# A change to a kernel

A Trainium2 kernel in Tile for eight cores. Each change is traced through the code before it is run; then its result is given, and at the end why.

## The inputs

From the reference program:

~~~python
kernel_name = 'mk_decoder_preln_d1_seqx_r4_80fc40'
~~~

The reference program's inputs, by name, type and shape, before any split over the cores:

~~~text
x: bfloat16 [8, 256, 512]
ctx_512: bfloat16 [8, 256, 128]
L0_attn_Wq: bfloat16 [512, 512]
L0_attn_Wkv: bfloat16 [512, 256]
L0_attn_Wo: bfloat16 [512, 512]
L0_attn_bo: bfloat16 [512]
L0_ffn_gate_w: bfloat16 [32, 512]
L0_ffn_gate_bias: bfloat16 [32]
L0_ffn_w1: bfloat16 [32, 512, 256]
L0_ffn_w2: bfloat16 [32, 256, 512]
L0_ffn_w3: bfloat16 [32, 512, 256]
L0_ffn_shared_gate: bfloat16 [512, 512]
L0_ffn_shared_up: bfloat16 [512, 512]
L0_ffn_shared_down: bfloat16 [512, 512]
~~~

## The kernel

This version passes the check below. Parts that the changes do not touch are left out, as marked.

~~~python
from contextlib import ExitStack
import ml_dtypes
import numpy as np
import concourse.bass as bass
from concourse import mybir
from concourse.libnrt import ArmIdentity
from concourse.replica_groups import crosses_d2d, dma_engine_bitmask_d2d
F32 = mybir.dt.float32
F16 = mybir.dt.float16
BF = mybir.dt.bfloat16
I32 = mybir.dt.int32
AF = mybir.ActivationFunctionType
ALU = mybir.AluOpType
AX = mybir.AxisListType
ET = mybir.EngineType
ALL8 = [list(range(8))]
MESH = ("core_a", "core_b", "hbm")
EPS = 1e-5
WARM = 36
MAXREC = 5000.0
ALLGOOD = int(np.float32(128 * 100).view(np.int32))
UN = [(0, 0), (0, 1), (1, 0), (1, 1)]
PREV = {5: (0, 0), 6: (0, 1), 7: (0, 2), 10: (0, 3), 13: (1, 0), 15: (1, 1)}
LOGIT = {9: (0, 0), 11: (0, 1), 12: (0, 2), 14: (0, 3)}
def input_shard_spec():
    return {
        "x": (MESH, None, None),
        "ctx_512": (MESH, None, None),
        "L0_ffn_w1": (MESH, None, None),
        "L0_ffn_w2": (MESH, None, None),
        "L0_ffn_w3": (MESH, None, None),
    }
# ... lines 33 to 45 left out
def _masked_distance():
    p = np.arange(128)[:, None, None]
    q = p + 128 * np.arange(2)[None, :, None]
    k = (64 + (64 + np.arange(192)) % 192)[None, None, :]
    d = np.abs(q - k)
    return np.where(d <= 64, -1e9, -d).astype(np.float32).reshape(128, -1)
def _const16():
# ... lines 53 to 55 left out
    iota256 = np.tile(np.concatenate([2 * p, 2 * p + 1])[None, :], (128, 1))
    c = np.arange(16)[None, :]
    tok = 2 * p[:, None] + 256 * (c // 2) + c % 2 - 2047
    iota16 = np.tile(np.arange(16)[None, :], (128, 1))
    iota8 = np.tile(np.arange(8)[None, :] - 64, (128, 1))
# ... lines 61 to 71 left out
def kernel(tc, ins, outs):
# ... lines 73 to 77 left out
    cf_np = np.concatenate([np.eye(128), np.tile(1e-30 * np.arange(1, 33)[None, :], (128, 1)),
                            np.tile((2.0 ** -0.5) ** np.arange(1, 17)[None, :], (128, 1)),
                            np.tile(2048.0 - 128.0 * (np.arange(16) // 2) - 1024.0 * (np.arange(16) % 2), (128, 1))], 1).astype(np.float32)
# ... lines 81 to 86 left out
    dxa = nc.dram_tensor("x3_all", [8, 128, 2, 512], F16)
    dob = nc.dram_tensor("slots_all", [2049, 256], BF)
    with tc.sbuf_pool(name="sb", bufs=1) as sb, tc.sbuf_pool(name="wk", bufs=2) as wk, \
# ... lines 90 to 92 left out
        def S(shape, dt, name, pool=sb, **kw):
            return pool.tile(shape, dt, name=name, **kw)
        def P1(dt=F32, shape=None):
            ncnt[0] += 1
            return ps.tile(shape or [128, 512], dt, name=f"s1_{ncnt[0]}", tag="s1", bufs=4)
        def P2(dt=F32, shape=None):
            ncnt[0] += 1
            return ps2.tile(shape or [128, 2, 512], dt, name=f"s2_{ncnt[0]}", tag="s2", bufs=2)
        mm = nc.tensor.matmul
        V, A, G = nc.vector, nc.scalar, nc.gpsimd
# ... lines 103 to 149 left out
        def cc(i):
            return c16[:, offs[i][0]:offs[i][1]]
# ... lines 152 to 170 left out
        def rstd_of(var, n, name):
            ve = S([128, n], F32, name + "_ve")
            V.tensor_scalar(out=ve[:], in0=var, scalar1=EPS, scalar2=None, op0=ALU.add)
            r = S([128, n], F32, name + "_r")
            G.tensor_tensor(out=r[:], in0=ve[:], in1=neghalf[:, 0:n], op=ALU.pow)
            return r
        def warm(n, wide=True):
            w = P1()
            if not wide:
                for _ in range(n):
                    mm(w[:, 0:128], lhsT=one16[:], rhs=one16[:], start=True, stop=True)
                return
            for _ in range(n // 4):
                mm(w[:], lhsT=one16[:], rhs=one16[:].unsqueeze(1).to_broadcast([128, 4, 128]), start=True, stop=True)
            for _ in range(n % 4):
                mm(w[:, 0:128], lhsT=one16[:], rhs=one16[:], start=True, stop=True)
        LV = slice(64, 256)
# ... lines 188 to 223 left out
        def kproj(h):
            kp = P1(F32, [128, 2, 256])
            for g in range(2):
                for k in range(4):
                    mm(kp[:, g, 0:192], lhsT=wkr[:, k, 2 * h + g].rearrange("p r d -> p (r d)"), rhs=xT[:, k, LV], start=k == 0, stop=k == 3)
            return kp
        def kcopy(h, kp):
            V.tensor_copy(out=kT[:, 2 * h:2 * h + 2, 0:128], in_=kp[:, :, 64:192])
            V.tensor_copy(out=kT[:, 2 * h:2 * h + 2, 128:256], in_=kp[:, :, 0:128])
        def qproj(h):
            qp = P1()
            for g in range(2):
                for k in range(4):
                    mm(qp[:, g * 256:g * 256 + 192], lhsT=wq[:, k, (2 * h + g) * 128:(2 * h + g + 1) * 128], rhs=xT[:, k, LV],
                       start=k == 0, stop=k == 3)
            return qp
        def qscale(h, qp):
            V.tensor_tensor(out=qT[:, 2 * h:2 * h + 2, LV], in0=qp[:].rearrange("p (g n) -> p g n", g=2)[:, :, 0:192],
                            in1=bc2[:, :, LV].to_broadcast([128, 2, 192]), op=ALU.mult)
# ... lines 243 to 256 left out
        on = S([128, 2, 512], F16, "on", tag="t2b")
# ... lines 258 to 265 left out
        before = S([128, 8], BF, "before")
# ... lines 267 to 283 left out
        def sa_mask(gp, jp):
            pe = pts[gp, jp]
            V.tensor_tensor(out=pe[:], in0=pe[:], in1=ali[:, gp, jp], op=ALU.mult)
        tks = {}
        def ctx_keys(h):
            tk = tks[h] = P1(BF, [128, 4, 256])
            for gg in range(4):
                g = 4 * h + gg
                for kc in range(2):
                    nc.tensor.transpose(tk[:, gg, kc * 128:(kc + 1) * 128], ctxr[:, kc, g].rearrange("p r d -> p (r d)"), idb[:])
# ... lines 294 to 299 left out
        def av(a, gp):
            o = avo[a, gp] = P1(F32, [128, 8, 33])
            for gl in range(2):
                g = 2 * gp + gl
                if a == 0:
                    for c in range(2):
                        mm(o[0:64, gl * 4:gl * 4 + 4, :], lhsT=one16[:, 0:64],
                           rhs=va[:, c, g, :].unsqueeze(1).to_broadcast([128, 4, 33]), start=c == 0, stop=c == 1)
                for j in range(4):
                    pe = pts[gp, j // 2]
                    for s, pp in (((0, hi),), ((1, lo), (2, hi)))[a]:
                        mm(o[pp, gl * 4 + j, :], lhsT=pe[:, j % 2, gl, s, :], rhs=va[:, s + 1, g, :], start=True, stop=True)
        def av_out(a, gp):
            o = avo[a, gp]
            r = rec1[:, a, gp * 8:gp * 8 + 8]
            V.reciprocal(out=r, in_=o[:, :, 32])
            V.tensor_tensor(out=on[:, a, gp * 256:(gp + 1) * 256].rearrange("p (h d) -> p h d", d=32),
                            in0=o[:, :, 0:32], in1=r.unsqueeze(2).to_broadcast([128, 8, 32]), op=ALU.mult)
        wps, q2ps = {}, {}
        def proj_x(a, alloc=P1):
            wp = wps[a] = alloc()
            mm(wp[:], lhsT=idb[:], rhs=x_sb[:, a, :], start=True, stop=False)
            mm(wp[:], lhsT=one16[:], rhs=bo[:], start=False, stop=False)
        def proj_t(a):
            tp = P1(F16, [128, 4, 128])
            for k in range(4):
                nc.tensor.transpose(tp[:, k, :], on[:, a, k * 128:(k + 1) * 128], id16e[:])
            return lambda eng: eng(out=oT[:, a], in_=tp[:])
        def proj_w(a, ks=range(4)):
            for k in ks:
                mm(wps[a][:], lhsT=oT[:, a, k, :], rhs=wo[:, k, :], start=False, stop=k == 3)
# ... lines 331 to 360 left out
        def ln2_lo(a, h):
            cs = slice(256 * h, 256 * h + 256)
            hs = slice(16 * h, 16 * h + 16)
            V.tensor_tensor(out=hl[:, a, hs, 1, :], in0=qn[:, a, cs].rearrange("p (h d) -> p h d", d=16), in1=hl[:, a, hs, 0, :],
                            op=ALU.subtract)
        def q2(a, h, copy=V.tensor_copy):
            tq = P1(F16, [128, 4, 128])
            for i in range(4):
                g = 4 * h + i
                nc.tensor.transpose(tq[:, i, :], hl[:, a, 4 * g:4 * g + 4].rearrange("p h t d -> p (h t d)"), id16e[:])
            copy(out=q2T[:, a, 4 * h:4 * h + 4], in_=tq[:])
# ... lines 372 to 383 left out
        def gate_consts():
            tg = P1(BF, [128, 4, 32])
            for k in range(4):
                nc.tensor.transpose(tg[:, k, :], gw[:, k * 128:(k + 1) * 128], idb[0:32, 0:32])
            V.tensor_copy(out=gwT[:], in_=tg[:])
            V.tensor_scalar(out=gwF[:], in0=gwT[:], scalar1=0.5, scalar2=None, op0=ALU.mult)
            V.tensor_scalar(out=gbf[:], in0=gb16[:], scalar1=0.5, scalar2=None, op0=ALU.add)
        def gate_sums():
            tc_ = P1(F32, [128, 32])
            for k in range(4):
                mm(tc_[:], lhsT=one16[:], rhs=gwT[:, k, :], start=k == 0, stop=k == 3)
            V.tensor_scalar(out=csg[:], in0=tc_[:], scalar1=0.5, scalar2=None, op0=ALU.mult)
# ... lines 396 to 409 left out
        def avs(u):
            a, gp, jp = u // 8, (u % 8) // 2, u % 2
            if jp == 0:
                avps[a, gp] = P1(F32, [128, 2, 4, 17])
            t = avps[a, gp]
            for gl in range(2):
                for jj in range(2):
                    for kc in range(2):
                        mm(t[:, gl, 2 * jp + jj, :], lhsT=sps[u][:, jj, gl, kc, :], rhs=vc[:, kc, 2 * gp + gl, :],
                           start=kc == 0, stop=kc == 1)
        def fin(a, gp):
            t = avps[a, gp]
            r = rec2[:, a, 8 * gp:8 * gp + 8]
            V.reciprocal(out=r, in_=t[:, :, :, 16].rearrange("p g h -> p (g h)"))
            tmp = S([128, 8, 16], F32, "xtmp", wk)
            V.tensor_tensor(out=tmp[:], in0=t[:, :, :, 0:16].rearrange("p g h d -> p (g h) d"),
                            in1=r.unsqueeze(2).to_broadcast([128, 8, 16]), op=ALU.mult)
            sl = slice(gp * 128, gp * 128 + 128)
            V.tensor_tensor(out=x2[:, a, sl], in0=tmp[:].rearrange("p h d -> p (h d)"), in1=x1[:, a, sl], op=ALU.add)
            V.bn_stats(out=st3[:, a, gp, :], in_=x2[:, a, sl])
        def xtr(a, gp, copy=V.tensor_copy):
            tx = P1(F32, [128, 128])
            nc.tensor.transpose(tx[:], x2[:, a, gp * 128:gp * 128 + 128], idf)
            copy(out=x2T[:, a, gp], in_=tx[:])
        def logits(a, gp):
            if gp == 0:
                lgs[a] = P1(F32, [128, 32])
            mm(lgs[a][:], lhsT=x2T[:, a, gp, :], rhs=gwF[:, gp, :], start=gp == 0, stop=gp == 3)
        def stats3(a):
            V.bn_aggr(out=mv3[:, a, :], in_=st3[:, a])
            r3s[a] = rstd_of(mv3[:, a, 1:2], 1, f"ln3{a}")
        def nm3(a):
            nm = r3s["nm"] = S([128, 1], F32, "nm3")
            V.scalar_tensor_tensor(out=nm[:], in0=mv3[:, a, 0:1], scalar=-1.0, in1=r3s[a][:], op0=ALU.mult, op1=ALU.mult)
        def norm3(a, x3h=x3h):
            if a == 0:
                V.tensor_scalar(out=x3h[:, a, :], in0=x2[:, a, :], scalar1=mv3[:, a, 0:1], scalar2=r3s[a][:, 0:1],
                                op0=ALU.subtract, op1=ALU.mult)
            else:
                A.activation(out=x3h[:, a, :], in_=x2[:, a, :], func=AF.Identity, scale=r3s[a][:, 0:1], bias=r3s["nm"][:, 0:1])
        def htr(a):
            tp = P1(F16, [128, 4, 128])
            for k in range(4):
                nc.tensor.transpose(tp[:, k, :], x3h[:, a, k * 128:(k + 1) * 128], id16e[:])
            A.copy(out=hT[:, :, a * 128:(a + 1) * 128], in_=tp[:])
        gsc = {}
        def gate_a(a):
            u, t = S([128, 32], F32, f"gu{a}"), S([128, 32], F32, f"gth{a}")
            V.scalar_tensor_tensor(out=u[:], in0=csg[:], scalar=mv3[:, a, 0:1], in1=lgs[a][:], op0=ALU.mult, op1=ALU.subtract)
            A.activation(out=t[:], in_=u[:], func=AF.Tanh, scale=r3s[a][:, 0:1])
            e, rd = S([128, 32], F32, f"gex{a}"), S([128, 1], F32, f"grd{a}")
            V.tensor_scalar(out=rd[:], in0=r3s[a][:], scalar1=2.0, scalar2=None, op0=ALU.mult)
            A.activation(out=e[:], in_=u[:], func=AF.Exp, scale=rd[:, 0:1])
            gsc[a] = e, t
        def gate_w(a):
            e = gsc[a][0]
            yield V.tensor_scalar(out=e[:], in0=e[:], scalar1=1.0, scalar2=None, op0=ALU.add)
            yield V.reciprocal(out=scr[:, a, :], in_=e[:])
        gts = {}
        def run(*steps):
            steps = list(steps)
            while steps:
                for st in list(steps):
                    try:
                        next(st)
                    except StopIteration:
                        steps.remove(st)
        def gate_bc(a):
            scb, gs = S([128, 32], F32, f"gscb{a}"), gss[a]
            g8, gt = S([128, 4, 8], F32, f"g8{a}"), S([128, 8], F32, f"gt{a}")
            gts[a] = scb, gt
            yield V.scalar_tensor_tensor(out=scb[:], in0=gsc[a][1][:], scalar=-0.5, in1=gbf[:], op0=ALU.mult, op1=ALU.add)
            for i in range(4):
                yield V.max(out=g8[:, i, :], in_=scb[:, i * 8:i * 8 + 8])
            yield V.tensor_tensor(out=gs[:, 0:4], in0=g8[:, :, 0], in1=g8[:, :, 1], op=ALU.add)
            yield V.max(out=gt[:], in_=gs[:])
        def gate_d(a, mk=mk):
            (scb, gt), gs = gts[a], gss[a]
            sel, tv = S([128, 32], F32, f"gsel{a}"), S([128, 8], F32, f"gtv{a}")
            yield V.scalar_tensor_tensor(out=sel[:].rearrange("p (g e) -> p g e", e=8), in0=gs[:, 0:4].unsqueeze(2).to_broadcast([128, 4, 8]),
                                         scalar=gt[:, 1:2], in1=scb[:].rearrange("p (g e) -> p g e", e=8), op0=ALU.is_ge, op1=ALU.mult)
            yield V.tensor_tensor(out=sel[:], in0=sel[:], in1=cte, op=ALU.subtract)
            yield V.max(out=tv[:], in_=sel[:])
            yield V.tensor_scalar(out=mk[:, a, :], in0=sel[:], scalar1=tv[:, 3:4], scalar2=None, op0=ALU.is_ge)
# ... lines 494 to 623 left out
        av(1, 1)
        av_out(1, 0)
        ln2_stats(0)
        av_out(1, 1)
        proj_x(1)
        warm(8)
        ot1 = proj_t(1)
        ln2_q(0, 0)
        ln2_lo(0, 0)
        ln2_q(0, 1)
        ot1(A.copy)
        gate_sums()
        warm(14, False)
        q2(0, 0)
        warm(8, False)
        scores(0)
        scores(1)
        ln2_lo(0, 1)
        proj_w(1)
        q2(0, 1)
        scores(2)
        avs(0)
        ln2_stats(1)
        scores(3)
        ln2_q(1, 0)
        ln2_q(1, 1)
        avs(1)
        ln2_lo(1, 0)
        ln2_lo(1, 1)
        x2T = S([128, 2, 4, 128], F32, "x2T", tag="t4e2")
        gss = []
        for a in range(2):
            t = S([128, 8], F32, f"gs{a}")
            V.memset(t[:], -3e38)
            gss.append(t)
        for u in range(2, 16):
            if u + 2 < 16:
                scores(u + 2)
            a, gp = u // 8, (u % 8) // 2
            if u in PREV:
                xtr(*PREV[u], copy=A.copy if u == 15 else V.tensor_copy)
            if u == 4:
                q2(1, 0)
            if u == 8:
                q2(1, 1)
            if u in LOGIT:
                logits(*LOGIT[u])
            avs(u)
            if u < 14:
                warm(4 if u < 5 else 3)
            if u == 2:
                fin(0, 0)
            if u == 4:
                fin(0, 1)
            if u % 2 == 1 and u > 3:
                fin(a, gp)
            if u == 9:
                stats3(0)
            if u == 11:
                norm3(0)
        def shared_mm(dst, w, c, fs=range(4)):
            for f in fs:
                for k in range(4):
                    mm(dst[:, f, c * 128:(c + 1) * 128], lhsT=w[:, k, f * 128:(f + 1) * 128], rhs=hT[:, k, c * 128:(c + 1) * 128],
                       start=k == 0, stop=k == 3)
        def shared_sig(c):
            cs = slice(c * 128, (c + 1) * 128)
            A.activation(out=th[:, :, cs], in_=sg[:, :, cs], func=AF.Tanh, scale=0.5)
            A.copy(out=sgc[:, c], in_=sg[:, :, cs])
        def shared_su(c):
            A.activation(out=suc[:, c], in_=su[:, :, c * 128:(c + 1) * 128], func=AF.Copy, scale=0.5)
        def shared_p(c):
            V.scalar_tensor_tensor(out=th[:, :, c * 128:(c + 1) * 128], in0=th[:, :, c * 128:(c + 1) * 128], scalar=1.0, in1=sgc[:, c],
                                   op0=ALU.add, op1=ALU.mult)
        def shared_h(c):
            V.tensor_tensor(out=sT[:, :, c * 128:(c + 1) * 128], in0=th[:, :, c * 128:(c + 1) * 128], in1=suc[:, c], op=ALU.mult)
        xtr(1, 2, A.copy)
        logits(1, 0)
        logits(1, 1)
        xtr(1, 3, A.copy)
        logits(1, 2)
        stats3(1)
        gate_a(0)
        g0 = gate_bc(0)
        good = S([128, 100], F16, "good")
        V.tensor_scalar(out=good[:], in0=chk[:], scalar1=MAXREC, scalar2=None, op0=ALU.is_le)
        logits(1, 3)
        gate_a(1)
        nm3(1)
        for _ in range(5):
            next(g0)
        gps = P1(F32, [1, 100])
        mm(gps[:], lhsT=one16[:, 0:1], rhs=good[:], start=True, stop=True)
        warm(17, False)
        gjunk, gsum = S([1, 100], F32, "gjunk"), S([1, 1], F32, "gsum")
        A.activation(out=gjunk[:], in_=gps[:], func=AF.Copy, accum_out=gsum[:])
        norm3(1)
        def rest0():
            yield from g0
            yield from gate_d(0)
        run(gate_bc(1), rest0())
        run(gate_d(1))
        run(gate_w(0), gate_w(1))
        main.enter_context(tc.manual_schedule(engines={ET.Pool}))
        flag = nc.values_load(gsum[:].bitcast(I32), engines=(ET.Pool, ET.Activation, ET.PE, ET.DVE, ET.SP),
                              skip_runtime_bounds_check_because="only compared")
        with tc.If(flag != ALLGOOD, preferred_fallthrough_block=False):
            exact()
        am = S([128, 8, 2, 32], BF, "am")
        aw = S([128, 8, 2, 32], F16, "aw")
        routing = ExitStack()
        c2 = routing.enter_context(tc.collective(replica_groups=ALL8, shared_outs=[am[:], dxa[:], aw[:]], sems=3, stream="m"))
        c2.remote_dma_broadcast_einops(am[:], mk[:], remote_sem=c2.sems[0], repeat="R p a e -> S p R a e")
        c2.remote_dma_broadcast_einops(dxa[:], x3h[:], remote_sem=c2.sems[1], repeat="R p a f -> S R p a f")
        c2.wait_inc(c2.sems[0], 16, acquire=[am[:]])
        sg, su = P2(F32, [128, 4, 256]), P2(F32, [128, 4, 256])
        hT = S([128, 4, 256], F16, "hT", tag="t2a")
        th = S([128, 4, 256], BF, "th", tag="t4f")
        sT = S([128, 4, 256], BF, "sT", tag="t2d")
        wgt = S([128, 2, 32], F32, "wgt")
        ws = S([128, 2], F32, "ws")
        htr(0)
        htr(1)
        shared_mm(sg, wsg, 0, (0, 1, 2))
        sgc, suc = S([128, 2, 4, 128], BF, "sgc", tag="t4b"), S([128, 2, 4, 128], BF, "suc", tag="t4c")
        mo = S([128, 16, 4], BF, "mo")
        V.tensor_copy(out=mo[:], in_=am[:].rearrange("p r a e -> p (r a) e")[:, :, bass.ds(pidv * 4, 4)])
        V.tensor_tensor(out=wgt[:], in0=scr[:], in1=mk[:], op=ALU.mult)
        V.tensor_reduce(out=ws[:], in_=wgt[:], axis=AX.X, op=ALU.add)
        V.tensor_scalar(out=ws[:], in0=ws[:], scalar1=1e-20, scalar2=0.5, op0=ALU.add, op1=ALU.mult)
        V.reciprocal(out=ws[:], in_=ws[:])
        wg16 = S([128, 2, 32], F16, "wg16")
        V.tensor_tensor(out=wg16[:], in0=wgt[:], in1=ws[:].unsqueeze(2).to_broadcast([128, 2, 32]), op=ALU.mult)
        pe_ps = P1(F32, [128, 16, 4])
        mm(pe_ps[:], lhsT=tri, rhs=mo[:], start=True, stop=False)
        for c in range(15):
            mm(pe_ps[:, c + 1:16, :], lhsT=one16[:], rhs=mo[:, c:c + 1, :].to_broadcast([128, 15 - c, 4]),
               start=False, stop=c == 14)
        shared_mm(sg, wsg, 0, (3,))
        shared_sig(0)
        warm(2)
        halves = (slice(0, 256), slice(256, 512))
        parts = [(c, cols) for cols in halves for c in range(2)]
        accs = {}
        def acc_of(i):
            if i in accs:
                return False
            accs[i] = P1() if i < 2 else bank()
            return True
        dps = {}
        def down(c, fs=range(4)):
            if c not in dps:
                dps[c] = P1()
            for f in fs:
                mm(dps[c][:], lhsT=sT[:, f, c * 128:(c + 1) * 128], rhs=wsd[:, f, :], start=f == 0, stop=f == 3)
        def down_add(c):
            V.tensor_tensor(out=x2[:, c, :], in0=x2[:, c, :], in1=dps[c][:], op=ALU.add)
        shared_mm(su, wsu, 0)
        shared_su(0)
        shared_mm(sg, wsg, 1, (0, 1))
        posi = S([128, 16, 4], I32, "posi")
        V.scalar_tensor_tensor(out=posi[:], in0=mo[:], scalar=-1024.0, in1=pe_ps[:], op0=ALU.mult, op1=ALU.add)
        plo, phi = S([128, 16, 4], I32, "plo"), S([128, 16, 4], I32, "phi")
        V.tensor_scalar(out=phi[:], in0=posi[:], scalar1=4, scalar2=None, op0=ALU.arith_shift_right)
        V.tensor_scalar(out=plo[:], in0=posi[:], scalar1=15, scalar2=None, op0=ALU.bitwise_and)
        oa = S([128, 16, 4, 16], F16, "oa", tag="t2e")
        obt = S([128, 16, 4, 8], F16, "obt")
        obv = S([128, 2, 16, 32], F16, "obv")
        V.tensor_tensor(out=obt[:], in0=phi[:].unsqueeze(3).to_broadcast([128, 16, 4, 8]),
                        in1=iota8.unsqueeze(1).unsqueeze(1).to_broadcast([128, 16, 4, 8]), op=ALU.is_equal)
        ip = P1(F32, [128, 64])
        for q in range(2):
            cs = slice(8 * q, 8 * q + 8)
            G.tensor_tensor(out=obv[:, 0, cs], in0=obt[:, cs].rearrange("p c e j -> p c (e j)"),
                            in1=tokid[:, cs].unsqueeze(2).to_broadcast([128, 8, 32]), op=ALU.mult)
            V.tensor_tensor(out=oa[:, cs], in0=plo[:, cs].unsqueeze(3).to_broadcast([128, 8, 4, 16]),
                            in1=iota16.unsqueeze(1).unsqueeze(1).to_broadcast([128, 8, 4, 16]), op=ALU.is_equal)
        c2.remote_dma_broadcast_einops(aw[:], wg16[:], remote_sem=c2.sems[2], repeat="R p a e -> S p R a e")
        c2.wait_inc(c2.sems[1], 16, acquire=[dxa[:]])
        c2.wait_inc(c2.sems[2], 16, acquire=[aw[:]])
        routing.close()
        def slots(t):
            for c in range(16):
                mm(ip[0:64, 32 * t:32 * t + 32], lhsT=oa[:, c].rearrange("p e r -> p (e r)"), rhs=obv[:, t, c, :],
                   start=c == 0, stop=c == 15)
        def slots_im(t):
            im = S([64, 32], F16, f"im{t}")
            V.tensor_tensor(out=im[:], in0=ip[0:64, 32 * t:32 * t + 32], in1=bdiag[0:64, :], op=ALU.mult)
            return im
        def slots_mm(im):
            ip2 = P1(F32, [128, 4, 8])
            mm(ip2[:], lhsT=rsel[0:64, :], rhs=im[:], start=True, stop=True)
            return ip2
        def slots_sum(t, ip2):
            isel = S([128, 4, 8], F32, f"isel{t}")
            V.tensor_tensor(out=isel[:], in0=ip2[:], in1=dsel.unsqueeze(1).to_broadcast([128, 4, 8]), op=ALU.mult)
            V.tensor_reduce(out=isum[:, 4 * t:4 * t + 4], in_=isel[:], axis=AX.X, op=ALU.add)
        shared_p(0)
        isum = S([128, 8], F32, "isum")
        slots(0)
        slots_sum(0, slots_mm(slots_im(0)))
        shared_mm(sg, wsg, 1, (2, 3))
        shared_sig(1)
        shared_mm(su, wsu, 1)
        shared_su(1)
        gidx = S([128, 4], I32, "gidx")
        V.tensor_scalar(out=gidx[:], in0=isum[:, 0:4], scalar1=2047.0, scalar2=None, op0=ALU.add)
        xg = [S([128, 512], F16, f"xg{e}") for e in range(4)]
        for e in range(4):
            G.indirect_dma_start(out=xg[e][:], out_offset=None, in_=dxa[:].rearrange("r p a f -> (r p a) f"),
                                 in_offset=bass.IndirectOffsetOnAxis(ap=gidx[:, e:e + 1], axis=0))
        own = P1(F32, [128, 2, 32])
        mm(own[:], lhsT=tri, rhs=mk[:], start=True, stop=False)
        mm(own[:, 1, :], lhsT=one16[:], rhs=mk[:, 0, :], start=False, stop=False)
        for r in range(8):
            for a in range(2):
                mm(own[:], lhsT=before[:, r:r + 1].to_broadcast([128, 128]), rhs=am[:, r, a, :].unsqueeze(1).to_broadcast([128, 2, 32]),
                   start=False, stop=r == 7 and a == 1)
        own_v = own[:].rearrange("p a (r e) -> p a r e", e=4)[:, :, :, 0:2]
        key, kin = S([128, 2, 8, 2], F32, "key"), S([128, 2, 8, 2], F32, "kin")
        shared_h(0)
        shared_p(1)
        shared_h(1)
        down(0)
        down(1, (0, 1))
        V.scalar_tensor_tensor(out=kin[:], in0=own_v, scalar=128.0, in1=mk[:].rearrange("p a (r e) -> p a r e", e=4)[:, :, :, 0:2],
                               op0=ALU.is_lt, op1=ALU.mult)
        V.tensor_tensor(out=key[:], in0=rowk.rearrange("p (r e) -> p r e", e=2).unsqueeze(1).to_broadcast([128, 2, 8, 2]), in1=own_v,
                        op=ALU.subtract)
        wo_ = S([128, 16, 4], F16, "wo_")
        V.tensor_copy(out=wo_[:], in_=aw[:].rearrange("p r a e -> p (r a) e")[:, :, bass.ds(pidv * 4, 4)])
        V.tensor_tensor(out=obv[:, 1].rearrange("p c (e j) -> p c e j", j=8), in0=obt[:],
                        in1=wo_[:].unsqueeze(3).to_broadcast([128, 16, 4, 8]), op=ALU.mult)
        gall = S([128, 8, 4], F32, "gall")
        with tc.collective(replica_groups=ALL8, shared_outs=[gall[:]], sems=1, stream="i") as ci:
            ci.remote_dma_broadcast_einops(gall[:], isum[:, 0:4], remote_sem=ci.sems[0], repeat="R p e -> S p R e")
            ci.wait_inc(ci.sems[0], 16, acquire=[gall[:]])
        gloc = S([128, 8, 4], F32, "gloc")
        def ex_t(e):
            tp = P1(F16, [128, 4, 128])
            for k in range(4):
                nc.tensor.transpose(tp[:, k, :], xg[e][:, k * 128:(k + 1) * 128], id16)
            xgT = S([128, 4, 128], F16, f"xgT{e}")
            (A.copy if e % 2 else V.tensor_copy)(out=xgT[:], in_=tp[:])
            xgTs[e] = xgT
        xgTs = {}
        ex_t(0)
        down(1, (2, 3))
        wide.close()
        ps3 = wide.enter_context(tc.psum_pool(name="ps3", bufs=1))
        hy = [ps3.tile([128, 512], F32, name=f"s3_{i}") for i in range(4)]
        nhy = [0]
        def bank():
            nhy[0] += 1
            return hy[(nhy[0] - 1) % 4][:]
        dobv = [dob[1024 * e:1024 * e + 1024, :].rearrange("(r p) f -> r p f", p=128) for e in range(2)]
        oball = [S([128, 8, 256 if e < 2 else 512], BF, f"oball{e}") for e in range(4)]
        got = S([128, 2, 4, 256], BF, "got", tag="t4d")
        kt, grow = S([128, 2, 8], F32, "kt"), S([128, 8], I32, "grow")
        obm = [S([128, 512], BF, f"obm{e}") for e in range(4)]
        ohT = S([128, 4, 8, 256], F16, "ohT")
        tts, hps, hds, todo = {}, {}, {}, [(e, r) for e in range(4) for r in range(8)]
        def ex_u(e, i):
            hps[e, i] = bank()[:, 0:256].rearrange("p (f n) -> p f n", f=2)
            w = (w1, w3)[i]
            for f in range(2):
                for k in range(4):
                    mm(hps[e, i][:, f, :], lhsT=w[:, e, k, f * 128:(f + 1) * 128], rhs=xgTs[e][:, k, :], start=k == 0, stop=k == 3)
            if i == 0:
                tts[e] = S([128, 2, 128], F32, "tt", wk)
                A.activation(out=tts[e][:], in_=hps[e, 0], func=AF.Tanh, scale=0.5)
        def ex_g(e, i):
            hp = hps[e, i]
            if i == 0:
                V.scalar_tensor_tensor(out=tts[e][:], in0=tts[e][:], scalar=1.0, in1=hp, op0=ALU.add, op1=ALU.mult)
            else:
                hds[e] = S([128, 2, 128], BF, "hd", wk)
                V.scalar_tensor_tensor(out=hds[e][:], in0=tts[e][:], scalar=0.5, in1=hp, op0=ALU.mult, op1=ALU.mult)
        def ex_d(e):
            yp = bank()
            for f in range(2):
                mm(yp, lhsT=hds[e][:, f, :], rhs=w2[:, e, f, :], start=f == 0, stop=f == 1)
            for n, cols in enumerate(halves):
                A.activation(out=obm[e][:, cols], in_=yp[:, cols], func=AF.Copy, scale=isum[:, 4 + e:5 + e])
        def send(e, n):
            dst, pat = (dobv[e], "R p f -> S R p f") if e < 2 and n else (oball[e][:, :, halves[n]], "R p f -> S p R f")
            c3.remote_dma_broadcast_einops(dst, obm[e][:, halves[n]], remote_sem=c3.sems[2 * e + n], repeat=pat)
        def onehots(n):
            for _ in range(n):
                e, r = todo.pop(0)
                V.tensor_scalar(out=ohT[:, e, r, :], in0=iota256, scalar1=gloc[:, r, e:e + 1], scalar2=None, op0=ALU.is_equal)
        def arrive(e, n):
            c3.wait_inc(c3.sems[2 * e + n], 16, acquire=[dobv[e] if e < 2 and n else oball[e][:, :, halves[n]]])
        def comb(e, c, n):
            first = acc_of(2 * n + c)
            for r in range(8):
                mm(accs[2 * n + c][:, halves[n]], lhsT=ohT[:, e, r, c * 128:(c + 1) * 128], rhs=oball[e][:, r, halves[n]],
                   start=first and r == 0, stop=e == 3 and r == 7)
        fo = S([128, 2, 512], BF, "fo")
        fin_ = S([128, 8, 2, 512], BF, "fall", tag="big")
        def done(i):
            c, cols = parts[i]
            V.tensor_tensor(out=fo[:, c, cols], in0=accs[i][:, cols], in1=x2[:, c, cols], op=ALU.add)
        def take(c, k):
            V.tensor_tensor(out=x2[:, c, halves[1]], in0=x2[:, c, halves[1]], in1=got[:, c, k, :], op=ALU.add)
        with tc.collective(replica_groups=ALL8, shared_outs=[dob[0:2048, :]] + [t[:] for t in oball], sems=8, stream="o") as c3:
            ex_u(0, 0)
            ex_t(1)
            ex_u(0, 1)
            slots(1)
            ex_g(0, 0)
            ex_g(0, 1)
            im1 = slots_im(1)
            ex_u(1, 0)
            wsl = slots_mm(im1)
            slots_sum(1, wsl)
            ex_d(0)
            send(0, 0)
            send(0, 1)
            ex_t(2)
            ex_u(1, 1)
            ex_t(3)
            ex_g(1, 0)
            ex_g(1, 1)
            V.tensor_scalar(out=gloc[:], in0=gall[:], scalar1=toff[:, 0:1], scalar2=None, op0=ALU.add)
            ex_u(2, 0)
            ex_u(2, 1)
            ex_d(1)
            send(1, 0)
            send(1, 1)
            ex_u(3, 0)
            ex_g(2, 0)
            onehots(1)
            ex_g(2, 1)
            ex_u(3, 1)
            ex_d(2)
            send(2, 0)
            onehots(5)
            ex_g(3, 0)
            onehots(2)
            ex_g(3, 1)
            arrive(0, 0)
            comb(0, 0, 0)
            ex_d(3)
            comb(0, 1, 0)
            send(3, 0)
            send(2, 1)
            onehots(8)
            V.tensor_tensor(out=key[:], in0=key[:], in1=kin[:], op=ALU.mult)
            for a in range(2):
                V.max(out=kt[:, a, :], in_=key[:, a].rearrange("p r e -> p (r e)"))
            V.tensor_scalar(out=grow[:].rearrange("p (a k) -> p a k", a=2), in0=kt[:, :, 0:4], scalar1=-1.0, scalar2=2048.0,
                            op0=ALU.mult, op1=ALU.add)
            onehots(16)
            down_add(0)
            down_add(1)
            arrive(1, 0)
            comb(1, 0, 0)
            comb(1, 1, 0)
            arrive(0, 1)
            arrive(1, 1)
            for a in range(2):
                for k in range(4):
                    G.indirect_dma_start(out=got[:, a, k, :], out_offset=None, in_=dob[:],
                                         in_offset=bass.IndirectOffsetOnAxis(ap=grow[:, 4 * a + k:4 * a + k + 1], axis=0))
                if a == 0:
                    send(3, 1)
            for e, n in ((2, 0), (3, 0), (2, 1), (3, 1)):
                arrive(e, n)
        comb(2, 0, 0)
        comb(2, 1, 0)
        comb(3, 0, 0)
        done(0)
        comb(3, 1, 0)
        done(1)
        for c, k in ((0, 0), (0, 1), (0, 2), (1, 0), (0, 3), (1, 1)):
            take(c, k)
        comb(2, 0, 1)
        comb(3, 0, 1)
        done(2)
        take(1, 2)
        take(1, 3)
        comb(2, 1, 1)
        comb(3, 1, 1)
        done(3)
        with ExitStack() as last:
            c4 = last.enter_context(tc.collective(replica_groups=ALL8, shared_outs=[fin_[:]], sems=4, stream="f"))
            main.close()
            for arm in tc.SwitchCoreId([ET.Pool, ET.SP, ET.Activation], n=128):
                chip = [ArmIdentity(int(arm) - int(arm) % 8 + k, n=128) for k in range(8)]
                peers = [next(a.pa for a in chip if a.logical == arm.logical - arm.logical % 8 + r) for r in range(8)]
                masks = [dma_engine_bitmask_d2d() if crosses_d2d(peers[r].pnc, peers[0].pnc) else 0xFFFF for r in range(8)]
                me = arm.logical % 8
                if not me:
                    nc.sync.dma_start(out=out[0].rearrange("(c p) d -> p c d", p=128)[:, :, halves[0]], in_=fo[:, :, halves[0]])
                    c4.wait_entry_barrier(synchronizes=[fin_[:]])
                for i, (c, cols) in enumerate(parts):
                    if me:
                        c4.remote_dma(fin_[:, me, c, cols], fo[:, c, cols], remote_sem=c4.sems[i], pid=peers[0].pnc,
                                      routing_id=peers[0].rid, dma_engine_mask=masks[me])
                    else:
                        c4.wait_inc(c4.sems[i], sum(m.bit_count() for m in masks[1:]), acquire=[fin_[:, r, c, cols] for r in range(1, 8)])
                        rows = slice(c * 128, (c + 1) * 128)
                        nc.scalar.dma_start(out=out[1:5, rows, cols].rearrange("b p d -> p b d"), in_=fin_[:, 1:5, c, cols])
                        nc.sync.dma_start(out=out[5:8, rows, cols].rearrange("b p d -> p b d"), in_=fin_[:, 5:8, c, cols])
                        for c, cols in parts[i + 2:i + 3]:
                            nc.sync.dma_start(out=out[0, c * 128:(c + 1) * 128, cols], in_=fo[:, c, cols])
~~~

## The check

Each version is built for the chip and then run in the instruction-level simulator with its race detector on. The run must end, and the outputs must be finite and agree with the reference within bounds. A version can fail by a data race, a semaphore race, a deadlock, NaN or inf, wrong values, a read of memory that it has not written, or a refusal by the build. The simulator fills memory that was never written with NaN and refuses most reads of bytes that still belong to an earlier tile. Tile gives a tile its slot at its first write; tiles of one tag take their slots in the order in which the code first writes them, while other ready work may be reordered; a deadlock over slots is found when the kernel is built. The race detector takes semaphore waits and drains, with what follows from them, as order. Queue order serves between TensorE's matmuls and transposes, except in the row-tile case below; on another engine it does not order a compute instruction's write after an earlier compute instruction's read, whatever the distance. It also counts as data races, when nothing orders them, two engines on one PSUM bank and 32-partition quadrant, reads included; two matmuls from different row tiles of one tiling mode into one bank and quadrant; and two Pool instructions in which different Q7 cores both read or both write the same 16 partitions, the cores being counted from each operand's start partition. A wait on an engine's compute instruction covers its earlier compute instructions. Most reads of SBUF or PSUM bytes last written under another tensor's name are refused, padding included.

## Change 1, to the kernel above

~~~diff
--- before.py
+++ after.py
@@ -845,7 +845,8 @@
         shared_p(1)
         shared_h(1)
         down(0)
-        down(1, (0, 1))
+        slots(1)
+        down(1, (0,))
         V.scalar_tensor_tensor(out=kin[:], in0=own_v, scalar=128.0, in1=mk[:].rearrange("p a (r e) -> p a r e", e=4)[:, :, :, 0:2],
                                op0=ALU.is_lt, op1=ALU.mult)
         V.tensor_tensor(out=key[:], in0=rowk.rearrange("p (r e) -> p r e", e=2).unsqueeze(1).to_broadcast([128, 2, 8, 2]), in1=own_v,
@@ -868,7 +869,7 @@
             xgTs[e] = xgT
         xgTs = {}
         ex_t(0)
-        down(1, (2, 3))
+        down(1, (1, 2, 3))
         wide.close()
         ps3 = wide.enter_context(tc.psum_pool(name="ps3", bufs=1))
         hy = [ps3.tile([128, 512], F32, name=f"s3_{i}") for i in range(4)]
@@ -928,15 +929,14 @@
             V.tensor_tensor(out=x2[:, c, halves[1]], in0=x2[:, c, halves[1]], in1=got[:, c, k, :], op=ALU.add)
         with tc.collective(replica_groups=ALL8, shared_outs=[dob[0:2048, :]] + [t[:] for t in oball], sems=8, stream="o") as c3:
             ex_u(0, 0)
+            im1 = slots_im(1)
             ex_t(1)
+            wsl = slots_mm(im1)
             ex_u(0, 1)
-            slots(1)
+            slots_sum(1, wsl)
             ex_g(0, 0)
             ex_g(0, 1)
-            im1 = slots_im(1)
             ex_u(1, 0)
-            wsl = slots_mm(im1)
-            slots_sum(1, wsl)
             ex_d(0)
             send(0, 0)
             send(0, 1)
~~~

### Trace

1. The hunks, in order.
   - Hunk 1: `slots(1)` now sits between `down(0)` and the first part of `down(1)`. It touches PSUM tile `ip` (tag s1) columns 32:64, and SBUF `oa` and `obv[:, 1]`. `down(1, (0, 1))` becomes `down(1, (0,))`.
   - Hunk 2: `down(1, (2, 3))` becomes `down(1, (1, 2, 3))`, after `ex_t(0)`. It touches `dps[1]`, `sT` and `wsd`.
   - Hunk 3: inside collective c3, `slots(1)` is gone. `im1 = slots_im(1)` follows `ex_u(0, 0)`, `wsl = slots_mm(im1)` follows `ex_t(1)`, and `slots_sum(1, wsl)` follows `ex_u(0, 1)`. They touch `ip`, `im1`, one s1 tile and `isum[:, 4:8]`.
   - No shape, semaphore or tag is new.

2. Is the split of `down(1)` still one accumulation group? `start=f == 0, stop=f == 3`: f=0 starts in hunk 1, f=1 and 2 continue, f=3 stops in hunk 2. Each f occurs once. Between them run `ex_t(0)` transposes into another s1 tile, and two live tiles never share a bank. `sT[:, f, 128:256]` comes whole from `shared_h(1)`, which precedes both parts. The group closes correctly.

3. Do the chains in `ip` disturb each other? `slots(0)` ends its group (c = 0..15) in columns 0:32 before `slots(1)` starts in columns 32:64. The Trainium skill says that `first_mm` clears bits of the bank and not data, so the finished columns keep their values. `slots_im(0)` reads columns 0:32 earlier in the code, and Tile orders that read against the later PE write. Nothing fails here.

4. Do the s1 slots suffice? In first-write order from `ip`: `ip`, the `ip2` of t=0, `own`, `dps[0]`, `dps[1]`, the tile of `ex_t(0)`, that of `ex_t(1)`, then `wsl`. At `dps[1]`, `ip`, `own` and `dps[0]` are live, which makes four with it, since `ip2` was released after `slots_sum(0, ...)`. `ex_t(0)` takes the slot of `own` once `kin` and `key` have read it; those do not depend on `ex_t(0)`. `ip` is released at `slots_im(1)`, now before `ex_t(1)`. No cycle appears.

5. Are the operands of the moved `slots(1)` written by then? It runs
   `mm(ip[0:64, 32 * t:32 * t + 32], lhsT=oa[:, c]..., rhs=obv[:, t, c, :], ...)` with t=1.
   For `oa`: the q loop writes `oa[:, 0:8]` and `oa[:, 8:16]`, so c=0, c=7 and c=15 are all covered. That operand is in order.

6. For `obv`, shape `[128, 2, 16, 32]` F16, created in the printed text. Writers:
   - in the q loop, `G.tensor_tensor(out=obv[:, 0, cs], ...)` for cs 0:8 and 8:16, only index 0;
   - `V.tensor_tensor(out=obv[:, 1].rearrange("p c (e j) -> p c e j", j=8), in0=obt[:], in1=wo_[:]...)`, only index 1.

   No text after the creation of `obv` is left out, so these are all. The index-1 half is 16·32·2 = 1024 bytes per partition.

7. Where does the second writer stand after the change? The order is `shared_h(1)`, `down(0)`, `slots(1)`, `down(1, (0,))`, `kin`, `key`, `wo_`, then the write of `obv[:, 1]`. Formerly `slots(1)` stood inside c3, after that write, and so had a read-after-write edge. Now the read precedes the write in the traced order.

8. Could the scheduler put the write first anyway? Tile takes dependences from the code's access order. The matmul reads of `obv[:, 1, c, :]` at c=0, c=8 and c=15 come first, so the later V write becomes a write-after-read and must wait for them. The wrong order is therefore enforced, with no race. `wo_` itself needs `aw`, which was acquired earlier, but nothing ties `slots(1)` to it.

9. What does the read find? `obv` has no tag shared with another printed tile, and the tile has its slot since the index-0 writes. Bytes of index 1 have had no writer under this name. At c=0 `obv[:, 1, 0, :]` is unwritten on all 128 partitions. Had it gone on, the NaN fill would pass through `ip` columns 32:64, `im1`, `wsl` and `isum[:, 4:8]` into `scale=isum[:, 4 + e:5 + e]` and the outputs.

10. Remaining places: `slots_sum(1, wsl)` still precedes `ex_d(0)`, which first reads `isum[:, 4:8]`. The broadcast in ci reads `isum[:, 0:4]`, bytes disjoint from the later write. `slots_im` on V reads PSUM through one tensor input, which is legal.

11. The single fault is the read in step 7, certain on every schedule: the slot-weight half of `obv` is consumed before its only writer. Met first is the read of never-written SBUF by the first matmul of `slots(1)`; NaN downstream would be its consequence. The forecast is a failure by an unwritten read.

Verdict before the run: it reads memory that it has not written, or goes out of bounds (chance of passing: 3 in 100).

### Result

The version read memory that it had not written, or went out of bounds.

~~~text
concourse.bass_interp.WorkerFailure: Worker process crashed during simulation: 1 (exit code 1), 2 (exit code 1), 3 (exit code 1), 4 (exit code 1), 5 (exit code 1), 6 (exit code 1), 7 (exit code 1), 8 (exit code 1)
Worker 1 raised RuntimeError: Attempt to read data for sbuf tensor obv_1617 (id: 198) accessed memory that's uninitialized
(The other workers' errors are in this exception's `raised`, and on stderr.)
~~~

## Trying a fix

Steps 7 and 9 of the trace found this fault. The message's `obv_1617` (id 198) is the SBUF tile `obv`, and its uninitialized bytes are index 1, read by the moved `slots(1)`. The repair places that call directly after the `obv[:, 1]` write, still ahead of `ex_t(0)`.

~~~diff
--- before.py
+++ after.py
@@ -846,5 +846,4 @@
         shared_h(1)
         down(0)
-        slots(1)
         down(1, (0,))
         V.scalar_tensor_tensor(out=kin[:], in0=own_v, scalar=128.0, in1=mk[:].rearrange("p a (r e) -> p a r e", e=4)[:, :, :, 0:2],
@@ -856,4 +855,5 @@
         V.tensor_tensor(out=obv[:, 1].rearrange("p c (e j) -> p c e j", j=8), in0=obt[:],
                         in1=wo_[:].unsqueeze(3).to_broadcast([128, 16, 4, 8]), op=ALU.mult)
+        slots(1)
         gall = S([128, 8, 4], F32, "gall")
         with tc.collective(replica_groups=ALL8, shared_outs=[gall[:]], sems=1, stream="i") as ci:
~~~

All sixteen matmuls of `slots(1)` now follow the only writer of index 1, so Tile makes them wait for it. TensorE may wait there for `aw`, whose sends precede this point on every core and need nothing later. The four s1 slots still suffice: `own` is released by `kin` and `key` before `ex_t(0)`. `down(1)` stays one group in its own bank. A hidden second fault seems unlikely. Chance of passing: 92 in 100.

The patched version passed the check.

The run confirms that reading index 1 of `obv` after its writer passes with the early `slots_im(1)`, the split `down(1)` and four s1 slots; it was not run on a chip. The patch cures the fault. It gives up the place of `slots(1)` straight after `down(0)`, ahead of `wo_`, and TensorE may wait there for `aw`. After `ex_t(0)` would also stand behind the write.

## Why change 1 failed

Tile takes its dependences from the order of the code: a read traced before the write gets no producer, and the write has to wait for the read. Before the change, `slots(1)` stood in c3, behind its writer.

A chip (not run) would be harmed: the matmul would consume whatever SBUF held, and it would set the scale of `obm`. The rule comes from the message and the code's order.

The trace in hindsight. The forecast was right. Steps 6 to 9 decided it: the writers listed by index, the place of the index-1 write, then the enforced write-after-read. The refused read fits step 8: scheduling did not put the write first. Recounted: 16·32·2 = 1024 bytes per partition, c from 0 to 15, columns 32:64 of `ip` for t=1, and four live tiles at `dps[1]` in step 4 all hold. Steps 2, 3, 4 and 10 fit the patched version, which keeps the split of `down(1)`, the early `slots_im(1)` and the early `slots_sum(1, wsl)`. The NaN path of step 9 is not run, since the read itself was refused.

To carry over. When a helper call with an index argument moves earlier, list the writers of exactly that index of each operand and check that each whose result the call is to read stands before the new place; a writer of a sibling index does not cover it.
